# A change to a kernel

A Trainium2 kernel in raw Bass. Each change is traced through the code before it is run; then its result is given, and at the end why.

## The inputs

The reference program's inputs, by name, type and shape:

~~~text
L0_attn_x: float32 [4, 1024, 256]
L0_attn_Wqkvg: float32 [1024, 256]
L0_attn_bqkvg: float32 [1024]
L0_attn_wave_frequency: float32 [16]
L0_attn_wave_damping: float32 [16]
L0_attn_wave_phase: float32 [16]
L0_attn_field_coupling: float32 [16, 16]
L0_attn_Wout: float32 [256, 256]
L0_attn_bout: float32 [256]
L0_ffn_w_gate: float32 [704, 256]
L0_ffn_w_up: float32 [704, 256]
L0_ffn_w_down: float32 [256, 704]
L1_attn_w_qkv: float32 [256, 768]
L1_attn_w_out: float32 [256, 256]
L1_attn_b_out: float32 [256]
L1_ffn_Wr: float32 [256, 8]
L1_ffn_Wg: float32 [8, 256, 512]
L1_ffn_Wu: float32 [8, 256, 512]
L1_ffn_Wd: float32 [8, 512, 256]
L1_ffn_Sg: float32 [256, 512]
L1_ffn_Su: float32 [256, 512]
L1_ffn_Sd: float32 [512, 256]
~~~

## The kernel

This version passes the check below. Parts that the changes do not touch are left out, as marked.

~~~python
import concourse.bass as bass
from concourse import mybir
from contextlib import ExitStack
F32 = mybir.dt.float32
F32R = mybir.dt.float32r
BF16, F16 = mybir.dt.bfloat16, mybir.dt.float16
U32, U16 = mybir.dt.uint32, mybir.dt.uint16
ALU = mybir.AluOpType
ACT = mybir.ActivationFunctionType
AX = mybir.AxisListType
P = 128
B, N, D = 4, 1024, 256
# ... lines 13 to 15 left out
KD = D // P
NCH = T // 512
CH = 512
# ... lines 19 to 23 left out
TWO_PI = 6.2831850
ROUND = 12582912.0
C_ID, C_IOTA, C_CAUSAL, C_CHAN = 0, 128, 640, 896
C_HALF = 912
C_EPS = 920
C_TRI, C_ONE, C_DOWN = 928, 1056, 1184
C_TOKEN = 1192
C_END = 1224
FF = 704
# ... lines 33 to 44 left out
SLOTS = 3
AHEAD = 2
RX = 6
ORDER = ((0, 1, 6, 7, 4, 5, 2, 3), (4, 5, 2, 3, 0, 1, 6, 7))
# ... lines 49 to 57 left out
def wait(eng, sem, n):
    if not isinstance(n, int) or n > 0:
        eng.wait_ge(sem, n)
# ... lines 61 to 64 left out
def build(nc, cst, xT, x, wqkvgT, wave_cols, bias_cols, coupling_rows, woutT, bout, wgu_rows, wd_rows, wqk_T, wo_rows, bo, wr, experts, out):
    ctx = ExitStack()
    with ctx:
# ... lines 68 to 72 left out
            t = nc.alloc_sbuf_tensor_at(name, shape, dt, offset=base + place["at"])
# ... lines 74 to 76 left out
        def sem(name):
            return ctx.enter_context(nc.semaphore(name))
        arena = ctx.enter_context(nc.sbuf_tensor("arena", [P, 206 * 1024 // 4], F32))
        base = nc.sbuf_base - 206 * 1024
        PS = ctx.enter_context(nc.psum_tensor("PS", [P, 8, 512], F32))
        X = sb("X", [P, NT, D])
        C = sb("C", [P, C_END])
        ident = C[:, C_ID:C_ID + P]
# ... lines 85 to 91 left out
        XTD = nc.dram_tensor("tokens_transposed", [NCH, P, KD, CH], F32).ap()
        YS = nc.dram_tensor("expert_outputs", [NE * P, D], F32).ap()
        ld_b2 = sem("ld_b2")
        WQh, WQl = sb("WQh", [P, KD, 4 * D], F32R), sb("WQl", [P, KD, 4 * D], F32R)
        xraw = sb("xraw", [P, 2, KD, CH])
        xh, xl = sb("xh", [P, 2, KD, CH], F32R), sb("xl", [P, 2, KD, CH], F32R)
        eq, rq, eg, ek, rk = (sb(n, [P, 2, CH]) for n in ("eq", "rq", "eg", "ek", "rk"))
        qf, kf = sb("qf", [P, 2, CH]), sb("kf", [P, 2, CH])
# ... lines 100 to 103 left out
        DEP = sb("DEP", [P, KD, CH])
        dsum = sb("dsum", [P, KD, 2])
        cosA, sinA, cosB, sinB = (sb(n, [P, KD, CH]) for n in ("cosA", "sinA", "cosB", "sinB"))
        F1, F2, S1, S2 = (sb(n, [P, KD, CH]) for n in ("F1", "F2", "S1", "S2"))
        Y = sb("Y", [P, KD, CH])
        place["at"] += 4 * KD * CH
        gcol = sb("gcol", [P, KD])
        wave_at = place["at"] + 4 * KD * N
        Wv = sb("Wv", [P, 2, KD, N])
        place["at"] += 4 * KD * N
        wc = sb("wc", [P, 3, KD])
        bc = sb("bc", [P, 8])
        nbc = sb("nbc", [P, 2])
        ob, obr = sb("ob", [2, D]), sb("obr", [2, 2, D], F32R)
        onr = sb("onr", [2, P], F32R)
        nmr = sb("nmr", [P, 8])
        sm = sb("sm", [P, 24, KD])
# ... lines 121 to 151 left out
        (ld_b, q_scaled, q_sized, q_grid, wq_b, wt, wt_hi, wt_lo, xq_n, xq_m, xq_a, xq_b, xt, xt_hi, xt_lo, gu, hs_done, hq_b, ht, ht_hi,
         down, b_sum, b_mv, b_rs, b_ln, up_) = (sem("b_" + n) for n in (
# ... lines 154 to 157 left out
        rx = sb("rx", [P, RX, KD, CH])
# ... lines 159 to 164 left out
        XTh, XTl = sb("XTh", [P, 2, KD, P + CH], F32R), sb("XTl", [P, 2, KD, P + CH], F32R)
        YTh, YTl = sb("YTh", [P, 2, KD, CH], F32R), sb("YTl", [P, 2, KD, CH], F32R)
# ... lines 167 to 172 left out
        (c_ld, c_whi, c_wlo, c_wp, c_xt, c_xhi, c_xlo, c_y, c_yhi, c_ylo, c_z, c_zhi, c_zlo, c_sim, c_max,
         c_exp, c_pt, c_phi, c_plo, c_pv, c_res, c_bias, c_mv, c_rs, c_ln) = (sem("c_" + n) for n in (
            "ld", "whi", "wlo", "wp", "xt", "xhi", "xlo", "y", "yhi", "ylo", "z", "zhi", "zlo", "sim", "max",
            "exp", "pt", "phi", "plo", "pv", "res", "bias", "mv", "rs", "ln"))
# ... lines 177 to 190 left out
        Hh, Hl = sb("Hh", [P, 4, CH], F32R), sb("Hl", [P, 4, CH], F32R)
        gs, hb = sb("gs", [P, 2, EH]), sb("hb", [P, 2, EH])
        wide_down = nc.alloc_sbuf_tensor_at("wide_down", [P, EH // P * D], F32, offset=base + place["at"] + 4 * 1024)
        inner = [nc.alloc_sbuf_tensor_at(f"inner{c}", [P, 4, CH], F32, offset=base + place["at"] - 8 * 1024 * (3 - c)) for c in range(AHEAD)]
# ... lines 195 to 210 left out
        DTh, DTl = sb("DTh", [P, 2, KD, CH], F32R), sb("DTl", [P, 2, KD, CH], F32R)
# ... lines 212 to 216 left out
        late_rows = sb("late_rows", [P, KD, CH])
# ... lines 218 to 232 left out
        d_rt, d_rx = sem("d_rt"), sem("d_rx")
        (d_ld, d_xhi, d_xlo, d_lg, d_max, d_exp, d_oh, d_pre, d_raw, d_shi, d_slo, d_gu, d_si,
         d_hb, d_hhi, d_hlo, d_dn, d_add, d_xe0, d_xe1, e_t, e_xhi, e_xlo, e_gu, e_si, e_hb, e_ht, e_hhi, e_hlo, e_dn, e_y,
         e_st0, e_st1, w_ready, d_mv, d_rs, d_ln) = (sem("d_" + n) for n in (
            "ld", "xhi", "xlo", "lg", "max", "exp", "oh", "pre", "raw", "shi", "slo", "gu", "si",
            "hb", "hhi", "hlo", "dn", "add", "xe0", "xe1", "et", "exhi", "exlo", "egu", "esi", "ehb", "eht", "ehhi", "ehlo",
            "edn", "ey", "est0", "est1", "wready", "mv", "rs", "ln"))
        d_gr = [sem("d_gathered" + str(i)) for i in range(NCH)]
        d_gr_last, d_mv_last, d_rs_last, d_ln_last = (sem("d_" + n + "_last") for n in ("gr", "mv", "rs", "ln"))
        x_kept, d_tile, d_row, d_table, d_token_of, d_stage0, d_stage1, d_rows, d_row0, d_row1, d_last = (
            sem("d_" + n) for n in ("x_kept", "tile", "row", "table", "token_of", "stage0", "stage1", "rows", "row0", "row1", "last"))
        d_stage = (d_stage0, d_stage1)
        stages = [even_rows[:, i] for i in range(2)]
        stages += [t[:, 2 * i:2 * i + 2].rearrange("p a (b d) -> p (a b) d", d=D).bitcast(F32) for t in (Hh, Hl) for i in range(2)]
        d_xe, e_st = (d_xe0, d_xe1), (e_st0, e_st1)
        d_raw2 = sem("d_raw_on")
        xt_kept, d_lx, p_dev, high_part = (sem("d_" + n) for n in ("xt_kept", "lx", "p_dev", "high_part"))
        (ld_c, ld_wq, ld_wc, ld_x, ld_wo, ld_cp, ld_x0, ld_x1, s_out) = (
            sem(n) for n in ("ld_c", "ld_wq", "ld_wc", "ld_x", "ld_wo", "ld_cp", "ld_x0", "ld_x1", "s_out"))
        ld_xc = (ld_x0, ld_x1)
        (wq_hi, wq_lo, x_hi, x_lo, proj, act_q, dve_a, dve_v, act_s, dve_s, turns_done, pe_s) = (
            sem(n) for n in ("wq_hi", "wq_lo", "x_hi", "x_lo", "proj", "act_q", "dve_a", "dve_v",
                             "act_s", "dve_s", "turns_done", "pe_s"))
# ... lines 256 to 261 stand in the diff
            hi, lo = ((WGh[:, g], WGl[:, g]) if g < 4 else
                      (WD[:, 3 * (g - 4):3 * (g - 3)].rearrange("p a c -> p (a c)"), None))
            bank = (0, 6)[g % 2] if g < 4 else 5
            weights.append((hi, lo, PS[:, bank:bank + 2].rearrange("p a c -> p (a c)")[:, 0:FFP]))
# ... lines 266 to 272 stand in the diff
            sp.dma_start(wraw[:], wqkvgT).then_inc(ld_wq, 16)
            for h in range(2):
                sp.dma_start(xraw[:, h], xT[:, :, h * CH:(h + 1) * CH]).then_inc(ld_xc[h], 16)
            sp.dma_start(woraw[:], woutT).then_inc(ld_wo, 16)
            sp.dma_start(ob[:], bout.partition_broadcast(2)).then_inc(ld_wo, 16)
            sp.dma_start(X[:], x).then_inc(ld_x, 16)
            with sp.Fori(1, B) as b:
                for h in range(2):
                    sp.wait_ge(x_hi, 2 * b + h - 1)
                    sp.wait_ge(x_lo, 2 * b + h - 1)
                    sp.dma_start(xraw[:, h], xT[:, :, bass.ds((2 * b + h) * CH, CH)]).then_inc(ld_xc[h], 16)
            sp.wait_ge(proj, 8 * 2 * B)
            sp.dma_start(wrow[:, 0], wgu_rows[:, 0]).then_inc(ld_b, 16)
            sp.dma_start(wrow[:, 1], wgu_rows[:, 1]).then_inc(ld_b2, 16)
            sp.dma_start(wrow[:, 2], wd_rows).then_inc(ld_b2, 16)
            sp.wait_ge(ln_done, B)
            sp.dma_start(cw[:, 0:2], wqk_T).then_inc(c_ld, 16)
            sp.dma_start(cw[:, 2], wo_rows).then_inc(c_ld, 16)
            sp.dma_start(ob2[:], bo.partition_broadcast(P)).then_inc(c_ld, 16)
            sp.wait_ge(b_ln, NP)
            sp.dma_start(shared_raw[:], experts[E]).then_inc(d_raw, 16)
            sp.dma_start(wrr[:], wr).then_inc(d_ld, 16)
            sp.dma_start(raw_of[2][:], experts[0]).then_inc(d_raw, 16)
# ... lines 296 to 325 left out
            sp.wait_ge(s_out, 16 * (NCH + 1))
        @block.scalar
        def _(act):
            act.dma_start(wc[:], wave_cols).then_inc(ld_wc, 16)
            act.dma_start(bc[:], bias_cols).then_inc(ld_wc, 16)
            act.dma_start(cpl[:], coupling_rows).then_inc(ld_cp, 16)
            act.dma_start(C[:], cst).then_inc(ld_c, 16)
            act.wait_ge(ld_wq, 16)
            for k in range(KD):
                act.activation(WQh[:, k], wraw[:, k], ACT.Copy).then_inc(wq_hi, 1)
            def split_x(b, h):
                act.wait_ge(ld_xc[h], 16 * (b + 1))
                wait(act, proj, 8 * (2 * b + h - 1))
                act.activation(xh[:, h], xraw[:, h], ACT.Copy).then_inc(x_hi, 1)
            split_x(0, 0)
            split_x(0, 1)
            act.wait_ge(dve_s, 1)
            for m in range(KD):
                act.activation(cpe[:, m], cpl[:, m], ACT.Exp, bias=cs[:, 0, m:m + 1], accum_out=cs[:, 1, m:m + 1]).then_inc(act_s, 1)
            act.wait_ge(ld_wc, 32)
            act.activation(sm[:, 0], wc[:, 1], ACT.Abs)
            act.drain()
            act.activation(sm[:, 1], sm[:, 0], ACT.Exp, scale=-1.0)
# ... lines 349 to 355 stand in the diff
                        continue
                    m = j % 2
                    act.wait_ge(proj, 8 * c + ORDER[h].index(j) + 1)
# ... lines 359 to 371 stand in the diff
                    act.activation(xh[:, h], xraw[:, h], ACT.Copy).then_inc(x_hi, 1)
            features(0, 0)
# ... lines 374 to 392 stand in the diff
            def wave(b, par):
                for m in range(KD):
                    act.wait_ge(wave0, KD * b + m + 1)
                    act.activation(Wv[:, par, m, LAST + 1:], QG[:, m, par, LAST + 1:], ACT.Copy, scale=gcol[:, m:m + 1]).then_inc(w_tail, 1)
            def batch(b, before):
                features(b, 0)
                wave(b - 1, before)
                features(b, 1)
            def normalise(b):
                act.wait_ge(rs_done, b + 1)
                for i in range(TB):
                    last_ = act.activation(X[:, b * TB + i], X[:, b * TB + i], ACT.Identity, scale=rstd[:, i:i + 1], bias=nmr[:, i:i + 1])
                last_.then_inc(ln_done, 1)
            for b in range(1, B):
                batch(b, (b - 1) % 2)
                if b > 1:
                    normalise(b - 2)
            wave(B - 1, (B - 1) % 2)
            normalise(B - 2)
            def weights_high(g):
                act.wait_ge(wt, g + 1)
                act.activation(weights[g][0], weights[g][2], ACT.Copy).then_inc(wt_hi, 1)
            def weights_size(g):
                act.wait_ge(q_scaled, g + 1)
                act.activation(wq2[:, g % 2], wq1[g % 2][:], ACT.Abs, scale=MAGIC).then_inc(q_sized, 1)
            def x_size(u, par):
                act.wait_ge(xq_n, u + 1)
                act.activation(bm[:, par], bx[:, par], ACT.Abs, scale=MAGIC).then_inc(xq_m, 1)
            def h_size(v, par):
                act.wait_ge(q_scaled, v + 4)
                act.activation(hm[:, par], hx[:, par], ACT.Abs, scale=MAGIC).then_inc(q_sized, 1)
# ... lines 424 to 445 left out
            def normalise(v, par):
                act.wait_ge(b_rs, v + 1)
                for i in range(2):
                    last_ = act.activation(X[:, 2 * v + i], X[:, 2 * v + i], ACT.Identity, scale=brs[:, par, i:i + 1], bias=bnm[:, par, i:i + 1])
# ... lines 450 to 482 left out
            def fold_high():
                for j in range(2):
                    act.wait_ge(c_wp, j + 1)
                    act.activation(QKh[:, j].rearrange("p k c -> p (k c)"), PS[:, 2 + j], ACT.Copy, scale=(SCALE, 1.0)[j]).then_inc(c_whi, 1)
            def x_high(c, h):
# ... lines 488 to 490 left out
                if h == 1:
                    act.activation(XTh[:, 1, :, 0:P], XTh[:, 0, :, CH:].bitcast(F32), ACT.Copy).then_inc(c_xhi, 1)
# ... lines 493 to 501 left out
            def exponentials(c, j):
                act.wait_ge(c_max, 2 * c + j + 1)
                for w in (2 * j, 2 * j + 1):
                    act.activation(sc[:, w], sc[:, w], ACT.Exp, bias=sneg[:, w:w + 1], accum_out=ssum[:, w:w + 1]).then_inc(c_exp, 1)
# ... lines 506 to 510 left out
            def normalise_chunk(c, h):
                act.wait_ge(c_rs, c + 1)
                for i in range(4):
                    last_ = act.activation(X[:, 4 * c + i], X[:, 4 * c + i], ACT.Identity, scale=crs[:, h, i:i + 1], bias=cnm[:, h, i:i + 1])
# ... lines 515 to 529 left out
            act.preload_act_table(ACT.Exp)
# ... lines 531 to 583 left out
            act.activation(sco[:], sco[:], ACT.Exp).then_inc(d_exp, 1)
# ... lines 585 to 590 left out
            def normalise(c, first, end):
                act.wait_ge(d_rs, c + 1)
                for i in range(first, end):
                    last_ = act.activation(X[:, 4 * c + i], X[:, 4 * c + i], ACT.Identity, scale=rstd4[:, c, i:i + 1], bias=nmr4[:, c, i:i + 1])
# ... lines 595 to 653 left out
                normalise(c, 0, 4)
            normalise(NCH - 1, 0, 2)
            act.wait_ge(d_rs_last, 1)
            at = 4 * (NCH - 1) + 2
            act.activation(X[:, at], X[:, at], ACT.Identity, scale=rstd4[:, NCH - 1, 2:3], bias=nmr4[:, NCH - 1, 2:3]).then_inc(d_ln_last, 1)
        @block.gpsimd
        def _(pool):
            pool.memset(zrow[:], 0.0)
            pool.wait_ge(ld_c, 16)
            pool.wait_ge(dve_s, 2)
            pool.tensor_tensor(cpe[:], cpe[:], cs[:, 2].unsqueeze(2).to_broadcast([P, KD, HEADS]), ALU.mult)
            pool.drain()
            for m in range(KD):
                pool.tensor_tensor(QG[:, m, 1, CH:CH + D].rearrange("p (j d) -> p j d", d=HD),
                                   cpe[:, m].unsqueeze(2).to_broadcast([P, HEADS, HD]),
                                   C[:, C_CHAN:C_CHAN + HD].unsqueeze(1).to_broadcast([P, HEADS, HD]),
                                   ALU.mult).then_inc(mix_set, 1)
            def inverse_deviation(b):
                pool.wait_ge(mv_done, b + 1)
                wait(pool, ln_done, b)
                pool.tensor_tensor(rstd[:], mv[:, :, 1], C[:, C_EPS:C_EPS + TB], ALU.add)
                pool.tensor_tensor(nmr[:], zrow[:, 0:TB], mv[:, :, 0], ALU.subtract)
                pool.drain()
# ... lines 677 to 685 stand in the diff
            def dequantise(dst, x_, s_, n, done):
                pool.tensor_tensor(dst.rearrange("p (b e) -> p b e", e=BLK), x_.rearrange("p (b e) -> p b e", e=BLK),
                                   s_.unsqueeze(2).to_broadcast([P, n // BLK, BLK]), ALU.mult).then_inc(done, 1)
            def x_grid(u, par):
                pool.wait_ge(xq_a, u + 1)
                wait(pool, xt, u)
                dequantise(bq[:], bx[:, par], qsc[:, par, 0:XB], 2 * D, xq_b)
            def dequantise_weights(g):
                pool.wait_ge(q_grid, g + 1)
                dequantise(wrow[:, g], wq1[g % 2][:], wsc[:, g % 2], 2 * FFP, wq_b)
            dequantise_weights(0)
            inverse_deviation(B - 1)
            dequantise_weights(1)
            x_grid(0, 0)
            pool.wait_ge(ln_done, B)
            pool.memset(hq[:, :, :, FF:], 0.0)
            def h_grid(v, par):
                pool.wait_ge(q_grid, v + 4)
                wait(pool, ht, 2 * v - 2)
                for i in range(2):
                    half = slice(i * FF, (i + 1) * FF)
                    dequantise(hq[:, par, i, 0:FF], hx[:, par, half],
                               qsc[:, 1 - par, XB + i * FF // BLK:XB + (i + 1) * FF // BLK], FF, hq_b)
            def deviation(v, par):
                pool.wait_ge(b_mv, v + 1)
                wait(pool, b_ln, v - 1)
                pool.tensor_tensor(brs[:, par], bmv[:, par, :, 1], C[:, C_EPS:C_EPS + 2], ALU.add)
                pool.tensor_tensor(bnm[:, par], zrow[:, 0:2], bmv[:, par, :, 0], ALU.subtract)
                pool.drain()
                pool.tensor_tensor(brs[:, par], brs[:, par], C[:, C_HALF:C_HALF + 2], ALU.pow)
# ... lines 716 to 739 left out
            def deviation2(c, h):
                pool.wait_ge(c_mv, c + 1)
                wait(pool, c_ln, c - 1)
                pool.tensor_tensor(crs[:, h], cmv[:, h, :, 1], C[:, C_EPS:C_EPS + 4], ALU.add)
                pool.tensor_tensor(cnm[:, h], zrow[:, 0:4], cmv[:, h, :, 0], ALU.subtract)
                pool.drain()
                pool.tensor_tensor(crs[:, h], crs[:, h], C[:, C_HALF:C_HALF + 4], ALU.pow)
# ... lines 747 to 767 left out
            def split_expert(e):
# ... lines 769 to 772 left out
                pool.tensor_tensor(lo, raw, hi.bitcast(F32), ALU.subtract).then_inc(w_ready, 1)
            def split_part(e, n):
                place_, half, cols = (e + 2) % SLOTS, n % 2, slice(n // 2 * 2 * D, (n // 2 + 1) * 2 * D)
                hi, lo, raw = (t[:, cols].rearrange("p (n d) -> p n d", d=D) for t in (hi_of[place_], lo_of[place_], raw_of[place_]))
                if half == 0:
                    pool.tensor_tensor(hi, raw, zrow[:, :].unsqueeze(1).to_broadcast([P, 2, D]), ALU.add).then_inc(high_part, 1)
                else:
                    pool.wait_ge(high_part, PARTS // 2 * (e - 2) + n // 2 + 1)
                    last_ = pool.tensor_tensor(lo, raw, hi.bitcast(F32), ALU.subtract)
                    if n == PARTS - 1:
                        last_.then_inc(w_ready, 1)
            def fetch(out_, i, done):
                pool.indirect_dma_start(out=out_, out_offset=None, in_=XD,
                                        in_offset=bass.IndirectOffsetOnAxis(ap=token_of[:, i:i + 1], axis=0)).then_inc(done, 16)
# ... lines 787 to 791 left out
            def gather_tokens(first, end, split=None, part=0, every_=2):
                for g in range(first, end):
                    if g >= STAGES:
                        pool.wait_ge(d_rows, 16 * (g - STAGES + 1))
                    for n, i in enumerate(range(*GROUPS[g])):
# ... lines 797 to 843 left out
            def deviation4(n, first, end, strips=slice(0, 4), done=d_rs):
                chunks, width = slice(first, end), strips.stop - strips.start
                eps, half = (C[:, at:at + width].unsqueeze(1).to_broadcast([P, end - first, width]) for at in (C_EPS, C_HALF))
                zeros = zrow[:, 0:width].unsqueeze(1).to_broadcast([P, end - first, width])
                pool.tensor_tensor(rstd4[:, chunks, strips], mv4[:, chunks, strips, 1], eps, ALU.add)
                pool.tensor_tensor(nmr4[:, chunks, strips], zeros, mv4[:, chunks, strips, 0], ALU.subtract).then_inc(p_dev, 1)
                pool.wait_ge(p_dev, 2 * n + 1)
                pool.tensor_tensor(rstd4[:, chunks, strips], rstd4[:, chunks, strips], half, ALU.pow).then_inc(p_dev, 1)
                pool.wait_ge(p_dev, 2 * n + 2)
                pool.tensor_tensor(nmr4[:, chunks, strips], nmr4[:, chunks, strips], rstd4[:, chunks, strips], ALU.mult).then_inc(done, end - first)
# ... lines 854 to 869 left out
        def _(dve):
            def split_low(b, h):
                dve.wait_ge(x_hi, 2 * b + h + 1)
                dve.tensor_tensor(xl[:, h], xraw[:, h], xh[:, h].bitcast(F32), ALU.subtract).then_inc(x_lo, 1)
            def weight_low(k):
                dve.wait_ge(wq_hi, k + 1)
                dve.tensor_tensor(WQl[:, k], wraw[:, k], WQh[:, k].bitcast(F32), ALU.subtract).then_inc(wq_lo, 1)
            weight_low(0)
            dve.wait_ge(ld_wc, 32)
            dve.tensor_scalar(sm[:, 6], wc[:, 0], 0.15915494309189535, None, ALU.mult)
            dve.tensor_scalar(sm[:, 7], wc[:, 2], 0.15915494309189535, None, ALU.mult)
            dve.tensor_scalar(nbc[:], bc[:, 6:8], 0.5, None, ALU.mult)
            weight_low(1)
            dve.drain()
            dve.tensor_scalar(sm[:, 4].bitcast(U32), sm[:, 6].bitcast(U32), 0xFFFFF000, None, ALU.bitwise_and)
            dve.tensor_scalar(sm[:, 13], sm[:, 7], ROUND, ROUND, ALU.add, ALU.subtract)
            split_low(0, 0)
            dve.wait_ge(ld_cp, 16)
            dve.tensor_reduce(cs[:, 0], cpl[:], AX.X, ALU.max, negate=True).then_inc(dve_s, 1)
            dve.memset(sm[:, 14], TWO_PI / 4)
            dve.memset(sm[:, 15], 0.0)
            dve.drain()
            dve.tensor_tensor(sm[:, 5], sm[:, 6], sm[:, 4], ALU.subtract)
            dve.tensor_tensor(sm[:, 17], sm[:, 7], sm[:, 13], ALU.subtract)
            dve.wait_ge(ld_c, 16)
            iota = C[:, C_IOTA:C_IOTA + CH]
            for m in range(KD):
# ... lines 897 to 903 stand in the diff
            dve.reciprocal(cs[:, 2], cs[:, 1]).then_inc(dve_s, 1)
            dve.drain()
            for m in range(KD):
                dve.scalar_tensor_tensor(Wv[:, 0, m, 0:CH], iota, sm[:, 5, m:m + 1], F1[:, m], ALU.mult, ALU.add)
# ... lines 908 to 925 stand in the diff
                    dve.scalar_tensor_tensor(qf[:, m], eq[:, m], 1.0, rq[:, m], ALU.min, ALU.add).then_inc(dve_a, 1)
            def keys(c):
                for m in range(KD):
                    dve.wait_ge(act_k, KD * c + m + 1)
                    dve.scalar_tensor_tensor(kf[:, m], ek[:, m], 1.0, rk[:, m], ALU.min, ALU.add).then_inc(dve_a, 1)
            def half(b, par, h):
                c = 2 * b + h
                tok = slice(h * CH, (h + 1) * CH)
                if h == 0:
                    queries(c)
                    keys(c)
                else:
                    keys(c)
                    queries(c)
                dve.drain()
                for m in range(KD):
                    dve.wait_ge(act_g, KD * c + m + 1)
                    dve.scalar_tensor_tensor(QG[:, m, par, tok], eg[:, m], 1.0, qf[:, m], ALU.add, ALU.mult).then_inc(dve_a, 1)
                for m in range(KD):
                    dve.wait_ge(proj, 8 * c + ORDER[h].index(6 + m) + 1)
                    if h == 0:
                        dve.scalar_tensor_tensor(DEP[:, m], PS[:, 6 + m], bc[:, 4 + m:5 + m], kf[:, m],
                                                 ALU.add, ALU.mult).then_inc(dve_v, 1)
                    else:
# ... lines 950 to 957 stand in the diff
            dve.tensor_tensor(sm[:, 19], sm[:, 3], sm[:, 1], ALU.mult)
            dve.tensor_scalar(sm[:, 22], wc[:, 1], 0.0, None, ALU.max)
            dve.drain()
            dve.tensor_scalar(sm[:, 10], sm[:, 9], 0.0, None, ALU.is_equal)
            dve.reciprocal(sm[:, 18], sm[:, 18])
            dve.drain()
            dve.tensor_tensor(sm[:, 9], sm[:, 9], sm[:, 10], ALU.add)
            dve.tensor_tensor(sm[:, 10], sm[:, 10], sm[:, 1], ALU.mult)
            dve.drain()
            dve.reciprocal(sm[:, 9], sm[:, 9])
            dve.tensor_tensor(sm[:, 22], sm[:, 22], sm[:, 10], ALU.add)
            dve.drain()
            dve.tensor_tensor(sm[:, 19], sm[:, 19], sm[:, 9], ALU.mult)
            dve.drain()
# ... lines 972 to 977 stand in the diff
                dve.tensor_scalar(sm[:, 12], sm[:, 12], 1e-8, None, ALU.max)
                dve.drain()
                dve.reciprocal(sm[:, 12], sm[:, 12])
                dve.drain()
                for k in range(KD):
                    dve.tensor_scalar(MC[:, k], MC[:, k], sm[:, 12, k:k + 1], 0.5, ALU.mult, ALU.mult).then_inc(mix_scaled, 1)
            def conv(b):
                dve.drain()
                dve.tensor_tensor(dsum[:, :, 0:1], dsum[:, :, 0:1], DEP[:, :, G - 1:G], ALU.add)
                dve.drain()
                dve.tensor_tensor(DEP[:, :, LAST:LAST + 1], DEP[:, :, LAST:LAST + 1], dsum[:, :, 0:1], ALU.add)
                dve.drain()
                dve.tensor_tensor(F1[:], DEP[:], cosA[:], ALU.mult)
                dve.tensor_tensor(F2[:], DEP[:], sinA[:], ALU.mult)
                dve.drain()
                for S, F in ((S1, F1), (S2, F2)):
                    for m in range(KD):
                        dve.tensor_tensor_scan(S[:, m], sm[:, 18, m:m + 1].to_broadcast([P, CH]), F[:, m], 0.0, ALU.mult, ALU.add)
                if b == 0:
                    mix_scale()
                else:
                    residual(b - 1)
                dve.drain()
                dve.tensor_tensor(F1[:], S1[:], cosB[:], ALU.mult)
                dve.tensor_tensor(F2[:], S2[:], sinB[:], ALU.mult)
                dve.drain()
                dve.tensor_tensor(Y[:], F1[:], F2[:], ALU.add).then_inc(y_sum, 1)
            def wave(b, par):
                for m in range(KD):
                    dve.wait_ge(coup, KD * b + m + 1)
                    dve.tensor_copy(gcol[:, m:m + 1], PS[:, m, LAST:LAST + 1])
                    dve.tensor_tensor(Wv[:, par, m, 0:LAST + 1], PS[:, m, 0:LAST + 1], QG[:, m, par, 0:LAST + 1], ALU.mult).then_inc(wave0, 1)
# ... lines 1010 to 1024 left out
            def batch(b, par, before):
                half(b, par, 0)
                if b < B - 1:
                    split_low(b + 1, 0)
# ... lines 1029 to 1031 left out
                half(b, par, 1)
                conv(b)
                if b < B - 1:
                    split_low(b + 1, 1)
            conv(0)
            split_low(1, 1)
# ... lines 1038 to 1049 left out
            def over_scale(x_, src, inv, done):
                dve.scalar_tensor_tensor(blocks(x_), blocks(src), BELOW_ONE, inv.unsqueeze(2).to_broadcast([P, inv.shape[1], BLK]),
                                         ALU.mult, ALU.mult).then_inc(done, 1)
            def to_grid(x_, m_, done):
                dve.scalar_tensor_tensor(x_, m_, MAGIC, x_, ALU.max, ALU.add)
                dve.drain()
                dve.scalar_tensor_tensor(x_, m_, MAGIC, x_, ALU.max, ALU.subtract).then_inc(done, 1)
# ... lines 1057 to 1082 left out
            def weights_low(g):
                dve.wait_ge(wt_hi, g + 1)
                dve.tensor_tensor(weights[g][1], weights[g][2], weights[g][0].bitcast(F32), ALU.subtract).then_inc(wt_lo, 1)
# ... lines 1086 to 1102 left out
            def x_low(u, par):
                dve.wait_ge(xt_hi, u + 1)
                dve.tensor_tensor(bxl[:, par].rearrange("p t k c -> p (t k c)"), PS[:, 4],
                                  bxh[:, par].rearrange("p t k c -> p (t k c)").bitcast(F32), ALU.subtract).then_inc(xt_lo, 1)
# ... lines 1107 to 1168 left out
            dve.tensor_tensor(cwl[:].rearrange("p a k c -> p (a k c)"), cw[:].rearrange("p a k c -> p (a k c)"),
                              cwh[:].rearrange("p a k c -> p (a k c)").bitcast(F32), ALU.subtract).then_inc(c_wlo, 1)
            def fold_low():
                for j in range(2):
                    dve.wait_ge(c_whi, j + 2)
                    dve.scalar_tensor_tensor(QKl[:, j].rearrange("p k c -> p (k c)"), PS[:, 2 + j], (SCALE, 1.0)[j],
                                             QKh[:, j].rearrange("p k c -> p (k c)").bitcast(F32), ALU.mult, ALU.subtract).then_inc(c_wlo, 1)
            step_pair = step
            def x_low(c, h):
                dve.wait_ge(c_xhi, halves(c, h) + 1)
                dve.tensor_tensor(XTl[:, h, :, P:], PS[:, 0:2], XTh[:, h, :, P:].bitcast(F32), ALU.subtract).then_inc(c_xlo, 1)
                if h == 1:
                    dve.tensor_copy(XTl[:, 1, :, 0:P], XTl[:, 0, :, CH:].bitcast(F32)).then_inc(c_xlo, 1)
            def y_low(c, h):
                dve.wait_ge(c_yhi, c + 1)
                dve.tensor_tensor(YTl[:, h], PS[:, 2:4], YTh[:, h].bitcast(F32), ALU.subtract).then_inc(c_ylo, 1)
            def z_low(c, h):
                dve.wait_ge(c_zhi, halves(c, h) + 1)
                dve.tensor_tensor(Zl[:, h, 1:].rearrange("p (a t) d -> p a (t d)", a=2), PS[:, 0:2],
                                  Zh[:, h, 1:].rearrange("p (a t) d -> p a (t d)", a=2).bitcast(F32), ALU.subtract).then_inc(c_zlo, 1)
# ... lines 1189 to 1197 left out
            def masked(c):
                for w in range(2):
# ... lines 1200 to 1202 left out
                    dve.tensor_tensor(sc[:, 2 * w:2 * w + 2], PS[:, 4 + w].rearrange("p (a c) -> p a c", a=2),
                                      C[:, C_CAUSAL:C_CAUSAL + 2 * P].unsqueeze(1).to_broadcast([P, 2, 2 * P]), ALU.add)
                    dve.drain()
                    dve.tensor_reduce(sneg[:, 2 * w:2 * w + 2], sc[:, 2 * w:2 * w + 2], AX.X, ALU.max, negate=True).then_inc(c_max, 1)
            def p_low(c):
                dve.wait_ge(c_exp, 4 * c + 4)
                dve.reciprocal(sinv[:], ssum[:])
                for w in range(2):
                    dve.wait_ge(c_phi, 2 * c + w + 1)
                    dve.tensor_tensor(PTl[:, 2 * w:2 * w + 2].rearrange("p a c -> p (a c)"), PS[:, 6 + w],
                                      PTh[:, 2 * w:2 * w + 2].rearrange("p a c -> p (a c)").bitcast(F32), ALU.subtract).then_inc(c_plo, 1)
# ... lines 1214 to 1253 left out
            def x_low(n, h, rows):
                dve.wait_ge(d_xhi, n + 1)
                dve.tensor_tensor(DTl[:, h], rows, DTh[:, h].bitcast(F32), ALU.subtract).then_inc(d_xlo, 1)
# ... lines 1257 to 1269 left out
            dve.tensor_copy(columns[:], C[:, C_IOTA:C_IOTA + P])
            dve.tensor_copy(tokens[:], C[:, C_TOKEN:C_TOKEN + NT].unsqueeze(2).to_broadcast([P, NT, 4]))
            dve.tensor_copy(tri[:], C[:, C_TRI:C_TRI + P])
            dve.tensor_copy(ones[:], C[:, C_ONE:C_ONE + P])
# ... lines 1274 to 1277 left out
            dve.tensor_tensor(SWl[:], shared_raw[:], SWh[:].bitcast(F32), ALU.subtract).then_inc(d_slo, 1)
            dve.tensor_tensor(lo_of[2], raw_of[2][:], hi_of[2].bitcast(F32), ALU.subtract).then_inc(w_ready, 1)
            dve.wait_ge(d_shi, 3)
            dve.tensor_tensor(lo_of[0], raw_of[0][:], hi_of[0].bitcast(F32), ALU.subtract).then_inc(w_ready, 1)
# ... lines 1282 to 1290 left out
            dve.tensor_tensor(sco[:], logits, each(rt[0][:]), ALU.subtract).then_inc(d_max, 1)
# ... lines 1292 to 1298 left out
            down_count = C[:, C_DOWN:C_DOWN + E]
            for j, (oh, top) in enumerate(((oh1, rt[2]), (oh2, rt[3]))):
# ... lines 1301 to 1329 left out
            for e in range(E):
                dve.tensor_tensor_scan(inc_[:, :, e], C[:, C_ONE:C_ONE + NT], tot[:, :, e], 0.0, ALU.mult, ALU.add)
            dve.drain()
            dve.tensor_tensor(slot[:], inc_[:], tot[:], ALU.subtract)
# ... lines 1334 to 1336 left out
            dve.tensor_scalar(r8[4][:], r8[0][:], ROUND, ROUND, ALU.add, ALU.subtract)
# ... lines 1338 to 1341 left out
            dve.tensor_tensor_scan(r8[2][:], C[:, C_ONE:C_ONE + E], r8[1][:], 0.0, ALU.mult, ALU.add)
            dve.drain()
            dve.tensor_tensor(r8[3][:], r8[2][:], r8[1][:], ALU.subtract)
            dve.tensor_copy(cum_tiles[:], r8[2][:])
            dve.tensor_tensor(bigt[:], r8[2][:].unsqueeze(1).to_broadcast([P, NE + 1, E]),
                              C[:, C_IOTA:C_IOTA + NE + 1].unsqueeze(2).to_broadcast([P, NE + 1, E]), ALU.is_le)
# ... lines 1348 to 1354 left out
            for j, oh in enumerate((oh1, oh2)):
# ... lines 1356 to 1363 left out
            dve.tensor_scalar(tile_of[:].rearrange("p t j d -> p (t j) d"), twice(tilef[:]), ROUND, ROUND, ALU.add, ALU.subtract)
# ... lines 1365 to 1391 left out
            dve.tensor_scalar(third[:], third[:], ROUND, ROUND, ALU.add, ALU.subtract)
# ... lines 1393 to 1406 left out
            def statistics(c, strips=range(4), done=d_mv):
# ... lines 1408 to 1414 left out
                last_.then_inc(done, 1)
            def shared(c, parts=((), (), (), ()), done=((), (), (), ())):
                for j in range(4):
# ... lines 1418 to 1425 left out
                    dve.tensor_tensor(Hl[:, j], hb[:, j % 2], Hh[:, j].bitcast(F32), ALU.subtract).then_inc(d_hlo, 1)
# ... lines 1427 to 1432 left out
                    for d in done[j]:
                        statistics(d)
            def x_low_e(i, h):
                dve.wait_ge(e_xhi, i + 1)
                dve.tensor_tensor(xel[:, h].rearrange("p a c -> p (a c)"), PS[:, h, 0:D],
                                  xeh[:, h].rearrange("p a c -> p (a c)").bitcast(F32), ALU.subtract).then_inc(e_xlo, 1)
# ... lines 1439 to 1442 left out
            def h_low_e(i, h):
                dve.wait_ge(e_hhi, i + 1)
                dve.tensor_tensor(hel[:, h].rearrange("p a c -> p (a c)"), PS[:, 4 + h],
                                  heh[:, h].rearrange("p a c -> p (a c)").bitcast(F32), ALU.subtract).then_inc(e_hlo, 1)
# ... lines 1447 to 1486 left out
            gated(last, 1)
            gated(last, 3)
            added(last, (1,))
            statistics(last, range(2, 4), d_mv_last)
            dve.wait_ge(d_rs_last, 1)
            at = 4 * last + 3
            dve.tensor_scalar(X[:, at], X[:, at], rstd4[:, last, 3:4], nmr4[:, last, 3:4], ALU.mult, ALU.add).then_inc(d_last, 1)
        @block.tensor
        def _(pe):
            def three(out_, wh, wl, vh, vl, first, last_):
                pe.matmul(out_, wh, vh, start=first, stop=False)
                pe.matmul(out_, wh, vl, start=False, stop=False)
                return pe.matmul(out_, wl, vh, start=False, stop=last_)
            def project(b, h):
                c = 2 * b + h
                pe.wait_ge(x_hi, c + 1)
                for j in ORDER[h]:
                    o = COLUMN[j]
                    cols = slice(o * P, (o + 1) * P)
                    if j < 6:
                        wait(pe, (act_q, act_g, act_k)[j // 2], KD * (c - 1) + j % 2 + 1)
                    else:
# ... lines 1509 to 1514 stand in the diff
                        pe.matmul(PS[:, j], WQh[:, k, cols], xh[:, h, k], start=k == 0, stop=False)
                    for k in range(KD):
                        if j == ORDER[0][0] and c == 0:
                            pe.wait_ge(wq_lo, k + 1)
                        pe.matmul(PS[:, j], WQl[:, k, cols], xh[:, h, k], start=False, stop=False)
                    if j == ORDER[h][0]:
                        pe.wait_ge(x_lo, c + 1)
                    for k in range(KD):
                        mm = pe.matmul(PS[:, j], WQh[:, k, cols], xl[:, h, k], start=False, stop=k == KD - 1)
                    mm.then_inc(proj, 1)
            def couple(b, c):
                pe.wait_ge(mix_scaled, KD)
                pe.wait_ge(y_sum, b + 1)
                for m in range(KD):
                    pe.wait_ge(act_q, KD * c + m + 1)
                    for k in range(KD):
                        mm = pe.matmul(PS[:, m], MC[:, k, m * P:(m + 1) * P], Y[:, k], start=k == 0, stop=k == KD - 1)
                    mm.then_inc(coup, 1)
            def out_project(b, c):
                pe.wait_ge(ob_rows, 1)
                pe.wait_ge(act_g, KD * (c + 1))
                pe.wait_ge(act_k, KD * (c + 1))
                for i in range(TB // 2):
                    pe.matmul(PS[:, 2 + i].rearrange("p (t d) -> p t d", d=D), onr[:], obr[:, 0].unsqueeze(1).to_broadcast([2, 2, D]),
                              start=True, stop=False)
                pe.wait_ge(w_tail, KD * (b + 1))
                for i in range(TB):
                    for k in range(KD):
                        mm = pe.matmul(PS[:, 2 + i // 2, (i % 2) * D:(i % 2 + 1) * D], Wv[:, b % 2, k, i * P:(i + 1) * P], woraw[:, k],
                                       start=False, stop=k == KD - 1 and i % 2 == 1)
                    mm.then_inc(oproj, 1)
            pe.wait_ge(wq_hi, KD)
            project(0, 0)
            pe.wait_ge(ld_c, 16)
            pe.wait_ge(mix_set, KD)
            for k in range(KD):
                pe.wait_ge(act_q, k + 1)
# ... lines 1552 to 1558 stand in the diff
                couple(b - 1, 2 * b)
                project(b, 1)
                out_project(b - 1, 2 * b + 1)
            couple(B - 1, 2 * B - 1)
            pe.wait_ge(ln_sum, TB // 2 * (B - 1))
            out_project(B - 1, 2 * B - 1)
            def weights_transpose(g):
                pe.wait_ge(wq_b, g // 2 + 1)
                if g < 4:
                    wait(pe, wt_lo, g - 1)
                else:
                    pe.wait_ge(wt_lo, 4)
                    pe.wait_ge(wt_hi, g)
                for j in range(6):
                    if g < 4:
                        src = wrow[:, g // 2, j * D + (g % 2) * P:j * D + (g % 2 + 1) * P]
                    else:
                        i = 3 * (g - 4) + j // 2
                        src = wrow[:, 2, (j % 2) * FFP + i * P:(j % 2) * FFP + (i + 1) * P]
                    t = pe.transpose(weights[g][2][:, j * P:(j + 1) * P], src, ident)
                t.then_inc(wt, 1)
            pe.wait_ge(wave0, KD * B)
            pe.wait_ge(dve_v, KD * 2 * B)
# ... lines 1582 to 1901 left out
def constants():
# ... lines 1903 to 1905 left out
    c[:, C_IOTA:C_IOTA + CH] = np.arange(CH)
# ... lines 1907 to 1911 left out
    c[:, C_TRI:C_ONE] = np.arange(P)[:, None] < np.arange(P)[None]
    c[:, C_ONE:C_DOWN] = 1.0
# ... lines 1914 to 1916 left out
def layout(**a):
# ... lines 1918 to 1927 left out
    cols = np.stack([heads(np.asarray(a["L0_attn_wave_" + n])) for n in ("frequency", "damping", "phase")], 1)
# ... lines 1929 to 1961 left out
~~~

## The check

Each version is built for the chip and then run in the instruction-level simulator with its race detector on. The run must end, and the outputs must be finite and agree with the reference within bounds. A version can fail by a data race, a semaphore race, a deadlock, NaN or inf, wrong values, a read of memory that it has not written, or a refusal by the build. The simulator fills memory that was never written with NaN and refuses most reads of bytes that still belong to an earlier tile. The race detector takes semaphore waits and drains, with what follows from them, as order. Queue order serves between TensorE's matmuls and transposes, except in the row-tile case below; on another engine it does not order a compute instruction's write after an earlier compute instruction's read, whatever the distance. It also counts as data races, when nothing orders them, two engines on one PSUM bank and 32-partition quadrant, reads included; two matmuls from different row tiles of one tiling mode into one bank and quadrant; and two Pool instructions in which different Q7 cores both read or both write the same 16 partitions, the cores being counted from each operand's start partition. A wait on an engine's compute instruction covers its earlier compute instructions. Most reads of SBUF or PSUM bytes last written under another tensor's name are refused, padding included.

## Change 1, to the kernel above

~~~diff
--- before.py
+++ after.py
@@ -256,6 +256,7 @@
         (mix_set, kernel_set, mix_scaled, y_sum, coup, wave0, w_tail, oproj, ob_rows, ln_sum, ln_done) = (
             sem(n) for n in ("mix_set", "kernel_set", "mix_scaled", "y_sum", "coup", "wave0", "w_tail",
                              "oproj", "ob_rows", "ln_sum", "ln_done"))
+        dve_r = sem("dve_r")
         mv_done, rs_done, act_g, act_k = sem("mv_done"), sem("rs_done"), sem("act_g"), sem("act_k")
         weights = []
         for g in range(6):
@@ -266,7 +267,7 @@
         BANK = (6, 4) + (6, 0) * ((NCH - 2) // 2)
         def down_parts(c, j):
             return 2 * AHEAD + 5 * (c - AHEAD) + (j + 1 if j < 3 else 5)
-        TABLES = ((cosA, sinA, F2, 15), (cosB, sinB, S2, 16))
+        TABLES = ((cosA, sinA, F2), (cosB, sinB, S2))
         block = ctx.enter_context(nc.Block())
         @block.sync
         def _(sp):
@@ -349,7 +350,7 @@
             act.activation(sm[:, 2], wc[:, 1], ACT.Exp)
             act.drain()
             act.activation(sm[:, 3], sm[:, 1], ACT.Ln, bias=1.0).then_inc(act_s, 1)
-            def features(b, h):
+            def features(b, h, rectify=True):
                 c = 2 * b + h
                 for j in ORDER[h]:
                     if j >= 6:
@@ -359,13 +360,19 @@
                     wait(act, dve_a, 6 * (c - 1) + FEATURE[1 - h][j // 2] + m)
                     ps = PS[:, j]
                     if j < 2:
-                        act.activation(eq[:, m], ps, ACT.Exp, bias=bc[:, j:j + 1])
-                        act.activation(rq[:, m], ps, ACT.Relu, bias=bc[:, j:j + 1]).then_inc(act_q, 1)
+                        exp_ = act.activation(eq[:, m], ps, ACT.Exp, bias=bc[:, j:j + 1])
+                        if rectify:
+                            act.activation(rq[:, m], ps, ACT.Relu, bias=bc[:, j:j + 1]).then_inc(act_q, 1)
+                        else:
+                            exp_.then_inc(act_q, 1)
                     elif j < 4:
                         act.activation(eg[:, m], ps, ACT.Tanh, bias=nbc[:, m:m + 1], scale=0.5).then_inc(act_g, 1)
                     else:
-                        act.activation(ek[:, m], ps, ACT.Exp, bias=bc[:, j - 2:j - 1])
-                        act.activation(rk[:, m], ps, ACT.Relu, bias=bc[:, j - 2:j - 1]).then_inc(act_k, 1)
+                        exp_ = act.activation(ek[:, m], ps, ACT.Exp, bias=bc[:, j - 2:j - 1])
+                        if rectify:
+                            act.activation(rk[:, m], ps, ACT.Relu, bias=bc[:, j - 2:j - 1]).then_inc(act_k, 1)
+                        else:
+                            exp_.then_inc(act_k, 1)
                 if not isinstance(b, int) or b < B - 1:
                     act.wait_ge(ld_xc[h], 16 * (b + 2))
                     act.wait_ge(proj, 8 * (c + 1))
@@ -374,19 +381,16 @@
             for k in range(KD):
                 act.wait_ge(pe_s, k + 1)
                 act.activation(MC[:, k], PS[:, k, 0:D], ACT.Copy).then_inc(act_s, 1)
-            for i, (cos_, sin_, turns, phase) in enumerate(TABLES):
-                act.wait_ge(turns_done, i + 1)
-                for m in range(KD):
-                    act.activation(cos_[:, m], turns[:, m], ACT.Abs, bias=sm[:, phase, m:m + 1], scale=-TWO_PI)
-                for m in range(KD):
-                    act.activation(sin_[:, m], turns[:, m], ACT.Sin, bias=sm[:, phase, m:m + 1], scale=-TWO_PI).then_inc(act_s, 1)
-                act.drain()
-                for m in range(KD):
-                    act.activation(cos_[:, m], cos_[:, m], ACT.Sin, bias=sm[:, 14, m:m + 1], scale=-1.0).then_inc(act_s, 1)
-            features(0, 1)
             act.wait_ge(dve_s, 3)
             for m in range(KD):
                 act.activation(Wv[:, 0, m, 0:CH], C[:, C_IOTA:C_IOTA + CH], ACT.Exp, scale=sm[:, 8, m:m + 1]).then_inc(act_s, 1)
+            for i, (cos_, sin_, turns) in enumerate(TABLES):
+                act.wait_ge(turns_done, i + 1)
+                for m in range(KD):
+                    act.activation(sin_[:, m], turns[:, m], ACT.Sin, bias=sm[:, 15, m:m + 1], scale=-TWO_PI).then_inc(act_s, 1)
+                for m in range(KD):
+                    act.activation(cos_[:, m], cos_[:, m], ACT.Sin, bias=sm[:, 14, m:m + 1], scale=-TWO_PI).then_inc(act_s, 1)
+            features(0, 1, rectify=False)
             act.wait_ge(kernel_set, KD)
             for m in range(KD):
                 act.activation(Wv[:, 0, m, CH:], Wv[:, 0, m, 0:CH], ACT.Abs, accum_out=sm[:, 12, m:m + 1]).then_inc(act_s, 1)
@@ -677,9 +681,6 @@
                 pool.tensor_tensor(rstd[:], rstd[:], C[:, C_HALF:C_HALF + TB], ALU.pow)
                 pool.drain()
                 pool.tensor_tensor(nmr[:], nmr[:], rstd[:], ALU.mult).then_inc(rs_done, 1)
-            for m in range(KD):
-                pool.wait_ge(act_s, 14 + m)
-                pool.tensor_tensor(Wv[:, 0, m, 0:CH], Wv[:, 0, m, 0:CH], cosB[:, m], ALU.mult).then_inc(kernel_set, 1)
             with pool.Fori(1, B - 1) as b:
                 inverse_deviation(b - 1)
             inverse_deviation(B - 2)
@@ -897,7 +898,6 @@
                 dve.tensor_scalar(F1[:, m], iota, sm[:, 4, m:m + 1], None, ALU.mult)
             dve.drain()
             dve.tensor_scalar(S1[:], F1[:], ROUND, ROUND, ALU.add, ALU.subtract)
-            dve.tensor_scalar(sm[:, 16], sm[:, 17], TWO_PI, None, ALU.mult)
             dve.drain()
             dve.tensor_tensor(F1[:], F1[:], S1[:], ALU.subtract)
             dve.wait_ge(act_s, 2)
@@ -908,18 +908,21 @@
             dve.drain()
             dve.tensor_scalar(F2[:], Wv[:, 0, :, 0:CH], ROUND, None, ALU.add)
             for m in range(KD):
-                dve.tensor_scalar(S2[:, m], Wv[:, 0, m, 0:CH], sm[:, 17, m:m + 1], ROUND, ALU.add, ALU.add)
-            dve.drain()
-            for turns in (F2, S2):
-                dve.scalar_tensor_tensor(turns[:, 0:KD], turns[:, 0:KD], ROUND, Wv[:, 0, :, 0:CH], ALU.subtract, ALU.subtract).then_inc(turns_done, 1)
+                dve.tensor_scalar(S1[:, m], Wv[:, 0, m, 0:CH], sm[:, 17, m:m + 1], None, ALU.add)
+            dve.drain()
+            dve.scalar_tensor_tensor(F2[:], F2[:], ROUND, Wv[:, 0, :, 0:CH], ALU.subtract, ALU.subtract)
+            dve.tensor_scalar(S2[:], S1[:], ROUND, None, ALU.add)
+            dve.drain()
+            dve.scalar_tensor_tensor(S2[:], S2[:], ROUND, S1[:], ALU.subtract, ALU.subtract)
             split_low(0, 1)
-            dve.wait_ge(ld_wo, 32)
-            dve.tensor_copy(onr[:], C[0:2, C_ONE:C_ONE + P])
-            dve.tensor_copy(obr[:, 1], ob[:])
-            dve.drain()
-            dve.tensor_tensor(obr[:, 0], ob[:], obr[:, 1].bitcast(F32), ALU.subtract)
-            dve.drain()
-            dve.tensor_copy(obr[0:1, 0], ob[0:1, :]).then_inc(ob_rows, 1)
+            dve.drain()
+            for cos_, _, turns in TABLES:
+                dve.tensor_scalar(cos_[:].bitcast(U32), turns[:].bitcast(U32), 0x7FFFFFFF, None, ALU.bitwise_and).then_inc(turns_done, 1)
+            def rectified(j, r_, bias, at):
+                for m in range(KD):
+                    dve.wait_ge(proj, 8 + ORDER[1].index(j + m) + 1)
+                    dve.tensor_scalar(r_[:, m], PS[:, j + m], bias[:, at + m:at + m + 1], 0.0, ALU.add, ALU.max).then_inc(dve_r, 1)
+                dve.drain()
             def queries(c):
                 for m in range(KD):
                     dve.wait_ge(act_q, KD * c + m + 1)
@@ -950,8 +953,6 @@
                         dve.scalar_tensor_tensor(kf[:, m], PS[:, 6 + m], bc[:, 4 + m:5 + m], kf[:, m],
                                                  ALU.add, ALU.mult, accum_out=dsum[:, m, 0:1]).then_inc(dve_v, 1)
                 dve.drain()
-            half(0, 0, 0)
-            split_low(1, 0)
             dve.wait_ge(act_s, 3)
             dve.tensor_scalar(sm[:, 9], sm[:, 1], 1.0, -1.0, ALU.add, ALU.add)
             dve.tensor_scalar(sm[:, 18], sm[:, 2], 1.0, None, ALU.add)
@@ -972,6 +973,20 @@
             dve.tensor_tensor(sm[:, 8], sm[:, 22], sm[:, 19], ALU.add)
             dve.drain()
             dve.tensor_scalar(sm[:, 8], sm[:, 8], -1.0, None, ALU.mult).then_inc(dve_s, 1)
+            half(0, 0, 0)
+            split_low(1, 0)
+            dve.wait_ge(ld_wo, 32)
+            dve.tensor_copy(onr[:], C[0:2, C_ONE:C_ONE + P])
+            dve.tensor_copy(obr[:, 1], ob[:])
+            dve.drain()
+            dve.tensor_tensor(obr[:, 0], ob[:], obr[:, 1].bitcast(F32), ALU.subtract)
+            dve.drain()
+            dve.tensor_copy(obr[0:1, 0], ob[0:1, :]).then_inc(ob_rows, 1)
+            rectified(4, rk, bc, 2)
+            for m in range(KD):
+                dve.wait_ge(act_s, 14 + m)
+                dve.tensor_tensor(Wv[:, 0, m, 0:CH], Wv[:, 0, m, 0:CH], cosB[:, m], ALU.mult).then_inc(kernel_set, 1)
+            rectified(0, rq, bc, 0)
             half(0, 0, 1)
             def mix_scale():
                 dve.wait_ge(act_s, 17)
@@ -1509,6 +1524,12 @@
                         wait(pe, dve_v, KD * (c - 1) + j - 5)
                     if h == 1 and j < 2:
                         wait(pe, wave0, KD * (b - 1) + j + 1)
+                        if b == 0:
+                            pe.wait_ge(act_s, 4 + j)
+                    if c == 2 and j < 2:
+                        pe.wait_ge(dve_r, KD + j + 1)
+                    if c == 2 and 4 <= j < 6:
+                        pe.wait_ge(dve_r, j - 3)
                     if h == 0 and 2 <= j < 6:
                         wait(pe, ln_sum, TB // 2 * (b - 1))
                     for k in range(KD):
@@ -1552,7 +1573,6 @@
                 for m in range(KD):
                     t = pe.transpose(PS[:, k, m * P:(m + 1) * P], QG[:, m, 1, CH + k * P:CH + (k + 1) * P], ident)
                 t.then_inc(pe_s, 1)
-            pe.wait_ge(act_s, 5)
             project(0, 1)
             for b in range(1, B):
                 project(b, 0)
~~~

### Trace

1. Hunks in order.
   - New semaphore `dve_r`. `TABLES` loses its phase column.
   - ACT `features` gains `rectify`. When it is false, ACT writes `eq` and `ek` but not `rq` and `rk`, and the Exp increments `act_q` or `act_k`.
   - ACT start: the `Wv` Exp moves ahead of the tables. The tables become Sin from `turns` and Sin in place on `cos_`. `features(0, 1, rectify=False)` follows.
   - Pool loses the `kernel_set` product.
   - DVE: `sm[:, 16]` goes, and `S1` now holds the phase-shifted turns. |turns| goes into `cosA` and `cosB`. `rectified` is added. The decay block moves before `half(0, 0, 0)`, and the `obr` block moves after it. The product moves to DVE between two `rectified` calls, on banks 4,5 and then 0,1.
   - PE: `act_s` waits of 4 and 5 sit inside `project(0, 1)`. Chunk 2 gains `dve_r` waits. The blanket wait `act_s, 5` is removed.

2. `act_s` counts with KD = 2. The `cpe` Exps give 1, 2, the Ln gives 3, and the MC copies give 4, 5. The `Wv` Exps give 6, 7. Table A gives sin 8, 9 and cos 10, 11. Table B gives sin 12, 13 and cos 14, 15. The Abs gives 16, 17. DVE's `wait_ge(act_s, 14 + m)` therefore lands exactly on `cosB[:, m]`, with `Wv` (6, 7) already covered. `mix_scale` still waits for 17. The counts agree.

3. Is the table arithmetic preserved? `F2` = round(v) - v, so Sin at scale -TWO_PI and zero bias (`sm[:, 15]`) gives sin(2πv). For B, `S1` = v + phase and `S2` = round(S1) - S1, which gives sin(2π(v + phase)). The cosine is sin(π/2 - 2π|t|) with |t| at most 0.5, so its argument stays between -π/2 and π/2. The removed `sm[:, 16]` has no printed reader left.

4. DVE hazards in that part. A drain follows the `F2` and `S1` writes, and another follows `S2 = S1 + ROUND`. A third follows `split_low(0, 1)`, before |turns| is formed. `turns_done` 1 and 2 come from the two masks, so ACT sees both `turns` and `cos_`. The mask is a bitwise op on U32 views with a raw immediate, the same form as the 0xFFFFF000 mask.

5. Can ACT's early Exp into `Wv[:, 0, m, 0:CH]` overtake DVE's reads of the turns? ACT waits for `dve_s` 3, which is now the `sm[:, 8]` negation. That stands after every read of the turns in `Wv` on DVE, with drains between. The needed inputs, `act_s` 3, precede `features(0, 0)` on ACT, so no cycle forms.

6. MC copies against `project(0, 1)`. ORDER[1] is 4, 5, 2, 3, 0, 1, 6, 7. Bank 0 is gated by `act_s` 4 and bank 1 by 5, each being the copy out of that bank. Banks 4, 5, 2, 3 keep their `act_k` and `act_g` waits, and 6, 7 keep `dve_v`. This closes.

7. PE reuse for chunk 2. `project(1, 0)` waits for `dve_r` 3, 4 on banks 0, 1 and 1, 2 on banks 4, 5. DVE emits 1, 2 from `rectified(4, ...)` and 3, 4 from `rectified(0, ...)`. PE cannot overwrite before DVE has read. For other chunks ACT alone reads these banks.

8. Are the two readers of chunk 1's banks ordered with each other?
   - ACT on bank 4: `act.wait_ge(proj, 8 * c + ORDER[h].index(j) + 1)` is `proj` 9, then `act.activation(ek[:, m], ps, ACT.Exp, ...)`.
   - DVE on bank 4: `dve.wait_ge(proj, 8 + ORDER[1].index(j + m) + 1)` is also `proj` 9, then `dve.tensor_scalar(r_[:, m], PS[:, j + m], ...)`.
   
   Both span 128 partitions of one bank. The Trainium skill's PSUM page states that ScalarE-read with VectorE-read on one bank and quadrant raises PSUM_COLLISION, with mostly wrong data for the readers.

9. Does another wait order ACT first? Before `rectified(4, ...)`, DVE waits for `act_q`, `act_k` and `act_g` of chunk 0, `act_s` 3, `x_hi` 3 and `ld_wo`. `x_hi` 3 is the copy at the end of `features(0, 0)`. None covers an instruction of `features(0, 1)`. `keys(1)`, which waits for `act_k` 3, comes only afterwards in `half(0, 0, 1)`.

10. Does another wait order DVE first? ACT's `dve_a` wait for c = 1 is `6 * 0 + FEATURE[0][...] + m`. The FEATURE values are left out. `half(0, 0, 0)` supplies `dve_a` 1 to 6, all before `rectified`. A value of 7 would need `keys(1)`, which waits for this very ACT pass and would hang, so it could not be an ordering that works. ACT's `turns_done` and `dve_s` waits also come from before. `kernel_set`, whose DVE source follows `rectified(4, ...)`, is awaited only after `features(0, 1, rectify=False)`. `proj` comes from PE, and PE waits for `dve_r` only at c == 2. Banks 4 and 5 have no edge either way.

11. Banks 0 and 1: DVE waits for `act_s` 14, 15, which ACT raises before `features(0, 1)`, and then `proj` 13, 14. ACT waits for the same `proj` 13, 14. Nothing orders these reads either, and here ACT and DVE are likely to be released by the same increment.

12. Remaining places. `rk` and `rq` overwrites follow the drain inside `half(0, 0, 0)` after their chunk 0 reads, and `rectified` drains before `keys`/`queries`. `onr` and `obr` keep their inner drains and `ld_wo` wait; `out_project` waits for `ob_rows`. The DVE product reads `cosB` after ACT's increment and writes `Wv` before `kernel_set`. `rectified(0, ...)` needs `proj` 13, which needs `act_s` 4 and work already issued, so there is no cycle. The tensor_scalar reads one PSUM tensor and writes fp32 SBUF, which is legal.

13. Weighing: counts, values and deadlock checks close. The fault is the pair of reads of banks 4, 5, 0 and 1 in chunk 1, by ACT's Exp and DVE's add/max, both gated by `proj` and by nothing that orders one after the other. The missing edge holds on every schedule, and the check counts reads on a shared bank and quadrant. The expected first failure is a PSUM bank race between ACT and DVE.

Verdict before the run: it fails with a data race (chance of passing: 4 in 100).

### Result

The version failed with a data race.

~~~text
PsumBankConflict: PSUM bank conflict (core 0): DVE READ(PS) and the earlier Activation READ(PS) both use PSUM bank 4, partitions 0-31, and nothing orders them: the earlier instruction is Activation instruction #38 and engine DVE is only synchronized with Activation instructions through #25.
Prior Instruction I-418 : ACT Activation wait:S[dve_a]>=3 out=[dt.float32@ek_63_set:[[1024, 128], [1, 512]]] in=[dt.float32@PS_set+2048:[[4096, 128], [1, 512]], dt.float32@bc_83_set+2:[[8, 128], [1, 1]], 1, 0] func=ActivationFunctionType.Exp  update:S[act_k]++1
Current Instruction I-2695 : DVE TensorScalarPtr wait:S[proj]>=9 out=[dt.float32@rk_64_set:[[1024, 128], [1, 512]]] in=[dt.float32@PS_set+2048:[[4096, 128], [1, 512]], dt.float32@bc_83_set+2:[[8, 128], [1, 1]], 0] op0=AluOpType.add reverse0=False op1=AluOpType.max reverse1=False apply_transpose=False is_tensor_scalar_addr=False is_scalar_tensor_tensor=False is_tensor_tensor_scan=False negate_second_output=False  update:S[dve_r]++1
~~~

## Trying a fix

Step 8 found this, steps 9 to 11 the absent order: I-418 is ACT's bank 4 `Exp` (`dve_a` 3), I-2695 is `rectified(4, ...)`, released by `proj` 9. `rectified` must await that `Exp`'s `act_k`, and on banks 0 and 1 `act_q`, per `m`; ACT stays unchanged.

~~~diff
--- before.py
+++ after.py
@@ -922,4 +922,5 @@
                 for m in range(KD):
                     dve.wait_ge(proj, 8 + ORDER[1].index(j + m) + 1)
+                    dve.wait_ge((act_q, act_g, act_k)[j // 2], KD + m + 1)
                     dve.tensor_scalar(r_[:, m], PS[:, j + m], bias[:, at + m:at + m + 1], 0.0, ALU.add, ALU.max).then_inc(dve_r, 1)
                 dve.drain()
~~~

With KD = 2, counts 3 and 4 of `act_k` and `act_q` are exactly chunk 1's `Exp` instructions, so each DVE read follows ACT's on all four banks. ACT reaches them needing only `turns_done`, `dve_s` 3 and `dve_a` values likely at most 6, all raised before `rectified`; `kernel_set` is awaited later, so no cycle forms. The remaining risk is a second race in the moved blocks that this one hid. Chance of passing: 87 in 100.

The patched version passed the check.

The run confirms that the added wait orders the reads and that no further fault shows in the simulator; the patched version was not run on a chip. It cures the fault. It gives up overlap between those reads, and the kept `proj` wait is now redundant. The forecast's "needing only `turns_done`, `dve_s` 3" is false: ACT also needs `proj` 9, 10, 13 and 14 there, and earlier `pe_s`. Its `dve_a` bound guesses at left-out FEATURE values.

## Why change 1 failed

The rule comes from the check: two engines on one PSUM bank and 32-partition quadrant must be ordered, reads included. In the original kernel ACT did both Exp and Relu on the query and key projections in these banks, so one engine read those projections.

On a chip the fault is real if the reads overlap, by the Trainium skill's PSUM page. This kernel was not run on a chip.

The trace in hindsight. Steps 8 to 10 decided it for banks 4 and 5, and step 11 for banks 0 and 1. Step 10 rested in part on the left-out FEATURE values. Its claim that a value of 7 would hang holds for bank 4 only: when ACT comes to bank 5, 0 or 1, it has already raised the `act_k` 3 that `keys(1)` awaits before it gives `dve_a` 7. The message shows a wait for `dve_a` 3 on bank 4, so the same FEATURE entry gives 4 on bank 5, and `half(0, 0, 0)` supplies both. Step 11 rests on the left-out FEATURE entry for banks 0 and 1. The patched version's pass bears it out: a wait above 6 there would deadlock, because DVE now awaits `act_q` 3 and 4 before `half(0, 0, 1)`.

Step 7 is too broad in "For other chunks ACT alone reads these banks": DVE's `wave` also reads `PS[:, m]`, banks 0 and 1, for the coupling result. On banks 0, 1, 4 and 5, what ACT alone reads in other chunks is the query and key projections; `out_project` also writes banks 4 and 5, and the reader of its result is not printed.

The semaphore counts in steps 2, 6, 7 and 11 recount correctly. The patched version's pass leaves the table and reordering work standing in the simulator. The message did not name the pairs on banks 5, 0 and 1, but the repair orders them too.

To carry over. When part of an engine's work on a PSUM result moves to another engine, check that the two readers are ordered with each other wherever they share a bank and 32-partition quadrant; a shared wait on the matmul's semaphore orders each after the write only.
